# A change to a kernel

A Trainium2 kernel in raw Bass. Each change is traced through the code before it is run; then its result is given, and at the end why.

## The inputs

The reference program's inputs, by name, type and shape:

~~~text
L0_attn_x: float32 [32, 256, 128]
L0_attn_wq: float32 [128, 1024]
L0_attn_wk_down: float32 [128, 64]
L0_attn_wv_down: float32 [128, 64]
L0_attn_wk_up: float32 [32, 128]
L0_attn_wv_up: float32 [32, 128]
L0_attn_wo: float32 [1024, 128]
L0_ffn_switch_w: float32 [128, 8]
L0_ffn_switch_b: float32 [8]
L0_ffn_w1: float32 [8, 128, 512]
L0_ffn_b1: float32 [8, 512]
L0_ffn_w2: float32 [8, 512, 128]
L0_ffn_b2: float32 [8, 128]
L1_attn_w_qkv: float32 [384, 128]
L1_attn_w_out: float32 [128, 128]
L1_attn_b_out: float32 [128]
L1_ffn_w_gate: int32 [384, 128]
L1_ffn_w_up: int32 [384, 128]
L1_ffn_w_down: int32 [128, 384]
L2_attn_ln_gamma: float32 [128]
L2_attn_ln_beta: float32 [128]
L2_attn_W_in: float32 [128, 512]
L2_attn_b_in: float32 [512]
L2_attn_conv_w: float32 [256, 3]
L2_attn_conv_b: float32 [256]
L2_attn_W_delta: float32 [256, 256]
L2_attn_b_delta: float32 [256]
L2_attn_W_out: float32 [256, 128]
L2_attn_b_out: float32 [128]
L2_ffn_W1: float32 [8, 512, 128]
L2_ffn_b1: float32 [8, 512]
L2_ffn_W2: float32 [8, 128, 512]
L2_ffn_b2: float32 [8, 128]
L3_attn_w_in: float32 [256, 128]
L3_attn_b_in: float32 [256]
L3_attn_w_a: float32 [128, 1, 32]
L3_attn_b_a: float32 [128]
L3_attn_w_b: float32 [128, 1, 32]
L3_attn_b_b: float32 [128]
L3_attn_w_out: float32 [128, 256]
L3_attn_b_out: float32 [128]
L3_ffn_wqkv: float32 [2, 128, 1536]
L3_ffn_q_scale: float32 [2, 64]
L3_ffn_k_scale: float32 [2, 64]
L3_ffn_wo: float32 [2, 512, 128]
L3_ffn_ln_g: float32 [2, 128]
L3_ffn_ln_b: float32 [2, 128]
L3_ffn_w1: float32 [2, 128, 682]
L3_ffn_b1: float32 [2, 682]
L3_ffn_w2: float32 [2, 341, 128]
L3_ffn_b2: float32 [2, 128]
~~~

## The kernel

This version passes the check below. Parts that the changes do not touch are left out, as marked.

~~~python
import itertools
from contextlib import ExitStack
from dataclasses import dataclass
import numpy as np
import concourse.bass as bass
from concourse import mybir
F32 = mybir.dt.float32
I32 = mybir.dt.int32
U32 = mybir.dt.uint32
BF16 = mybir.dt.bfloat16
ALU = mybir.AluOpType
ACT = mybir.ActivationFunctionType
AX = mybir.AxisListType
P = 128
B, T = 32, 256
# ... lines 16 to 22 left out
HEADS, N_KV, LAT = 8, 2, 32
# ... lines 24 to 36 left out
        self.inc = (sem, by)
    def at(self, i, n=0):
        first = self.base + (n + 1) * self.by
        return (self.sem, i * (self.per * self.by) + first)
# ... lines 41 to 53 left out
COMPUTE = [
    "mean", "centered", "squared", "variance", "deviation", "logged", "scaled", "normed", "copied",
    "projected", "freed_act", "freed_dve", "scores", "masked", "rowmax", "exps", "turned", "turned_sb",
    "mixed", "rowsum", "widened", "attended", "table", "sumsq", "rnorm", "straight", "crossed", "rotated", "unit",
    "up", "act_a", "act_b", "gated", "down", "silu", "weighed", "added", "prep", "prep_sb",
    "m1", "m2", "m3", "m4", "v1", "v2", "v3", "v4", "v5", "v6", "v7", "v8", "v9", "a1", "a2", "a3",
    "a4", "g1", "g2", "g3", "g4", "g5", "t_add", "first",
    "spread", "spread_sb", "q_ps", "q_sb", "k_ps", "k_sb", "v_ps", "v_sb", "o_ps", "o_sb",
    "v_mixed", "rawmax", "qt_ps", "qt_sb", "kt_ps", "kt_sb", "ot_ps", "ot_sb",
# ... lines 63 to 99 left out
        ps = ctx.enter_context(nc.psum_tensor("banks", [P, 8, C], F32))
# ... lines 101 to 127 left out
    views, at = [], 0
# ... lines 129 to 136 left out
    S = STEPS
# ... lines 138 to 148 left out
    S = STEPS
# ... lines 150 to 182 left out
def layer_norm(nc, ps, m, src, dst, ahead=(), clear=()):
    S, W = STEPS, 4
# ... lines 185 to 241 left out
def norm_pair(nc, ps, m, src, dst, dst2, gb):
    S, R, W = STEPS, 2 * ROUNDS, 4
    with ExitStack() as mem:
# ... lines 245 to 250 left out
        def out_free(c):
            return S["normed" if c % 2 == 0 else "added"].at(0, c // 2)
        with Stage(1, mean=R, squared=R, variance=R, logged=R, deviation=R, centered=R, scaled=R, copied=R, normed=R // 2,
                   added=R // 2, m1=R, m2=R, m3=R, a1=R, a2=R, a3=R, g1=R), nc.Block() as block:
            @block.tensor
            def _(pe):
                for n in range(R + 5):
# ... lines 258 to 264 left out
                    if 0 <= n - 2 < R:
# ... lines 266 to 271 left out
                        mm.then_inc(*S["copied"].inc)
# ... lines 273 to 281 left out
            def _(dve):
                for n in range(R + 4):
# ... lines 284 to 307 left out
                    if n % 2 == 0 and 0 <= n - 3 < R:
                        c = n - 3
                        dve.wait_ge(*S["copied"].at(0, c))
                        dve.tensor_copy(dst[:, tokens(c)], ps[:, 3 + c % 2]).then_inc(*S["added"].inc)
            @block.scalar
            def _(act):
                act.preload_act_table_set("natural_log_exp_and_others")
                for n in range(R + 6):
# ... lines 316 to 320 left out
                    if 0 <= n - 1 < R:
                        c = n - 1
                        act.wait_ge(*S["centered"].at(0, c))
                        if c >= 3:
                            act.wait_ge(*S["copied"].at(0, c - 3))
# ... lines 326 to 336 left out
                    if n % 2 == 1 and 0 <= n - 3 < R:
                        c = n - 3
                        act.wait_ge(*S["copied"].at(0, c))
                        act.activation(dst[:, tokens(c)], ps[:, 3 + c % 2], ACT.Copy).then_inc(*S["normed"].inc)
# ... lines 341 to 358 left out
def shift_in(pool, dst, src, i, u, width, free, parts=2, first=None):
    S = STEPS
# ... lines 361 to 364 left out
        at = (i * (parts * width) + u * width if first is None else first) + b * T
        pool.tensor_copy(dst[0:64, b, :], src[0:64, bass.ds(at, T)])
        last = pool.tensor_copy(dst[64:128, b, 1:T], src[64:128, bass.ds(at, T - 1)])
    last.then_inc(*S["copied"].inc)
# ... lines 369 to 410 left out
    S, R = STEPS, ROUNDS * 2
# ... lines 412 to 414 left out
        both, sb, zeros = buf("ident_switch", P, P + EXPERTS), buf("switch_b", P, EXPERTS), buf("zero_rows", P, 8, P)
# ... lines 416 to 532 left out
def latent_attention(nc, ps, m, w, first_pair, pairs, move, weights):
    S = STEPS
    W = 3 * P
    with ExitStack() as mem:
# ... lines 537 to 544 left out
        def here(i, n, per):
            return there(i, n, per, pairs)
        def pe_scores(pe, i, j):
            u, c, s = j % 8 // 4, j % 4 // 2, j % 2
            pe.wait_ge(*S["exps"].at(i, j - 2))
            if j % 4 == 0:
                pe.wait_ge(*S["k_sb"].at(i, j // 4))
                pe.wait_ge(*S["q_sb"].at(i, j // 4))
# ... lines 553 to 562 left out
                    mm = pe.matmul(bank(ps, b0 + e, 3, P)[64 * h:64 * h + 64, ::2], one[rows, rows],
                                   hide[rows, h:h + 1].to_broadcast([64, 2, P]), start=False, stop=True)
            mm.then_inc(*S["scores"].inc)
        def pe_turn(pe, i, j):
            pe.wait_ge(*S["exps"].at(i, j))
            pe.wait_ge(*S["turned_sb"].at(i, j - 1))
            for e in range(2):
                for k in range(3):
                    mm = pe.transpose(ps[:, 4 + e, k * P:(k + 1) * P], pr[:, j % 2, e, k * P:(k + 1) * P], m["ident"][:])
            mm.then_inc(*S["turned"].inc)
        def pe_mix(pe, i, g):
            u, c = g % 4 // 2, g % 2
            pe.wait_ge(*S["turned_sb"].at(i, 2 * g + 1))
            pe.wait_ge(*S["v_sb"].at(i, g // 2))
            if c == 0:
                pe.wait_ge(*S["attended"].at(i, g // 2 - 1))
            for kb in range(2):
                for r in range(4):
                    mm = pe.matmul(ps[32 * r:32 * r + 32, 6, c * T + kb * P:(c + 1) * T], v[:, u, kb, c * LAT:(c + 1) * LAT],
                                   pt[:, (2 * g + r // 2) % 4, r % 2, kb * T:T + kb * P], start=(kb == 0), stop=(kb == 1))
            mm.then_inc(*S["mixed"].inc)
        def pe_spread(pe, i, n):
            pe.wait_ge(*S["widened"].at(i, n))
            if here(i, n + 2, 2):
                pe.wait_ge(*S["k_sb"].at(i, n + 2))
            for c in range(2):
                for qb in range(2):
                    mm = pe.transpose(ps[:, 7, (2 * c + qb) * P:(2 * c + qb + 1) * P],
                                      wide[:, qb, c * P:(c + 1) * P], m["ident"][:])
            mm.then_inc(*S["spread"].inc)
        def pe_project(pe, i, n, w, name):
            for c in range(2):
                mm = pe.matmul(ps[:, 7, c * T:(c + 1) * T], w(c), xf[:, n % 2], start=True, stop=True)
            mm.then_inc(*S[name].inc)
        def pe_out(pe, i, n):
            pe.wait_ge(*S["attended"].at(i, n))
            for c in range(2):
                mm = pe.matmul(ps[:, 7, 0:T], wv[:, c], ot[:, c], start=(c == 0), stop=(c == 1))
            mm.then_inc(*S["o_ps"].inc)
        def pe_v(pe, i, n):
            for tb in range(2):
                mm = pe.matmul(ps[:, 7, T + tb * 64:T + (tb + 1) * 64], xf[:, n % 2, tb * P:(tb + 1) * P], wvd[:],
                               start=True, stop=True)
            mm.then_inc(*S["v_ps"].inc)
        names = dict(copied=2, scores=8, rowmax=8, exps=8, turned=8, turned_sb=8, mixed=4, rowsum=2, widened=2, spread=2,
                     spread_sb=2, attended=2, q_ps=2, q_sb=2, k_ps=2, k_sb=2, v_ps=2, v_sb=2, o_ps=2, o_sb=2)
        with Stage(pairs, **names), Stage(1, moved0=TOK), nc.Block() as block:
            @block.tensor
            def _(pe):
# ... lines 612 to 623 stand in the diff
                            pe.wait_ge(*S["k_sb"].at(i, u + 1))
                            pe.wait_ge(*S["spread_sb"].at(i, u - 1))
                            pe_project(pe, i, u + 1, lambda c: wq[:, c], "q_ps")
                        if at == 2:
                            if here(i, u + 1, 2):
                                pe.wait_ge(*S["q_sb"].at(i, u + 1))
                            if here(i, u - 1, 2):
                                pe_out(pe, i, u - 1)
                            if here(i, u + 1, 2):
                                pe_v(pe, i, u + 1)
                        if at == 3 and here(i, u + 2, 2):
                            pe.wait_ge(*S["o_sb"].at(i, u - 1))
                            pe.wait_ge(*S["v_sb"].at(i, u + 1))
                            pe.wait_ge(*S["copied"].at(i, u + 2))
                            pe_project(pe, i, u + 2, lambda c: wk[:, c].rearrange("p r l -> p (r l)"), "k_ps")
                written_out(pairs, 1, 1, body)
            @block.gpsimd
            def _(pool):
                tiles = iter(range(TOK))
                for i in range(-1, pairs + 1):
                    for u in range(2):
                        if here(i, u - 1, 2):
                            pool.wait_ge(*S["rowsum"].at(i, u - 1))
                            pool.wait_ge(*S["spread"].at(i, u - 2))
                            pool.tensor_copy(wide[:].rearrange("p q (h l) -> p (q h) l", l=LAT),
                                             rs[:].rearrange("p q h -> p (q h)").unsqueeze(2)
                                             .to_broadcast([P, 2 * HEADS, LAT])).then_inc(*S["widened"].inc)
                        if here(i, u + 2, 2):
                            at = (i * 2 + 2 * first_pair + u + 2) * T
                            pool.wait_ge(*S["v_ps"].at(i, u))
                            pool.tensor_copy(xf[:, u], m["xn"][:, at:at + T]).then_inc(*S["copied"].inc)
                        if here(i, u, 2):
                            for t in itertools.islice(tiles, TOK // (2 * pairs) - 1):
                                move(pool, t)
                            if here(i, u + 1, 2):
                                pool.wait_ge(*S["q_sb"].at(i, u + 1))
                            move(pool, next(tiles))
                pool.wait_ge(*S["moved0"].at(0, TOK - 1))
            @block.sync
            def _(sp):
                for dst, src in weights:
                    sp.dma_start(dst, src).then_inc(S["loaded"].sem, 16)
                sp.wait_ge(S["loaded"].sem, S["loaded"].base + 16 * len(weights))
            @block.scalar
            def _(act):
                act.preload_act_table_set("exp_and_others")
                def exps(i, j):
                    u, c, s = j % 8 // 4, j % 4 // 2, j % 2
                    act.wait_ge(*S["rowmax"].at(i, j))
# ... lines 673 to 682 left out
                def body(i):
                    for t in range(8):
# ... lines 685 to 687 left out
                        if at == 0 and here(i, u - 1, 2):
                            act.wait_ge(*S["spread"].at(i, u - 1))
                            act.wait_ge(*S["attended"].at(i, u - 2))
                            act.activation(rt[:], ps[:, 7], ACT.Copy).then_inc(*S["spread_sb"].inc)
                        if at == 1 and here(i, u + 1, 2):
                            act.wait_ge(*S["q_ps"].at(i, u + 1))
                            act.wait_ge(*S["scores"].at(i, 4 * u - 1))
                            act.activation(qt[:, 1 - u], bank(ps, 7, 2, T), ACT.Copy).then_inc(*S["q_sb"].inc)
                        if at == 2:
                            if here(i, u - 1, 2):
                                act.wait_ge(*S["o_ps"].at(i, u - 1))
                            if here(i, u + 1, 2):
                                act.wait_ge(*S["v_ps"].at(i, u + 1))
                                act.wait_ge(*S["mixed"].at(i, 2 * u - 1))
                                act.activation(v[:, 1 - u], ps[:, 7, T:T + P].rearrange("p (t l) -> p t l", t=2),
                                               ACT.Copy).then_inc(*S["v_sb"].inc)
                            if here(i, u - 1, 2):
                                act.wait_ge(S["first"].sem, PRIME)
                                act.activation(m["s"][:, bass.ds((i * 2 + 2 * first_pair + u - 1) * T, T)], ps[:, 7, 0:T], ACT.Copy)\
# ... lines 707 to 709 left out
            def _(dve):
# ... lines 711 to 717 left out
                def body(i):
                    for t in range(8):
# ... lines 720 to 724 left out
                        if at == 2 and here(i, u - 1, 2):
# ... lines 726 to 728 left out
                            dve.tensor_tensor(ot[:], bank(ps, 6, 2, T), rt[:].rearrange("p (c t) -> p c t", c=2), ALU.mult)\
                                .then_inc(*S["attended"].inc)
# ... lines 731 to 736 left out
                        if at == 3 and here(i, u + 2, 2):
                            dve.wait_ge(*S["k_ps"].at(i, u + 2))
                            dve.wait_ge(*S["scores"].at(i, t))
                            dve.tensor_copy(kt[:, u], bank(ps, 7, 2, T)).then_inc(*S["k_sb"].inc)
# ... lines 741 to 745 left out
    S = STEPS
# ... lines 747 to 752 left out
        before, ones = buf("before", P, P), buf("ones", P, E * TOK)
# ... lines 754 to 847 left out
def expert_tiles(nc, ps, m, r, up_w, down_w, bias2, sorted_x, sorted_y):
    S = STEPS
    G, LAG = TILES // 4, 2
    with ExitStack() as mem:
# ... lines 852 to 854 left out
        with Stage(1, turned=G, copied=G, up=TILES, gated=TILES, act_a=TILES, down=TILES, added=TILES, g1=TILES, g2=TILES,
                   fetched0=G // 3, fetched1=G // 3, fetched2=G // 3, stored0=G // 2, stored1=G // 2), nc.Block() as block:
            @block.sync
            def _(sp):
# ... lines 859 to 862 left out
                for g in range(G):
                    sp.wait_ge(*S["added"].at(0, 4 * g + 3))
# ... lines 865 to 871 left out
            def _(pe):
                def turn(g):
                    pe.wait_ge(*S[f"fetched{g % 3}"].at(0, g // 3))
                    pe.wait_ge(*S["copied"].at(0, g - 1))
# ... lines 876 to 879 left out
                for n in range(TILES + LAG):
                    if n < TILES:
                        pe.wait_ge(*S["g1"].at(0, n))
                        if n % 4 == 0:
                            pe.wait_ge(*S["copied"].at(0, n // 4))
# ... lines 885 to 890 left out
                    if d >= 0:
                        pe.wait_ge(*S["act_a"].at(0, d))
                        pe.wait_ge(*S["g2"].at(0, d))
                        pe.wait_ge(*S["added"].at(0, d - 2))
# ... lines 895 to 901 left out
            def _(pool):
                for n in range(TILES):
                    e = pool.value_load(r["tile"][0:1, n:n + 1], min_val=0, max_val=EXPERTS - 1)
                    pool.wait_ge(*S["added"].at(0, n - 4))
# ... lines 906 to 909 left out
            def _(act):
                act.preload_act_table_set("gelu_apprx_tanh_and_others")
                def take_w1(n):
# ... lines 913 to 915 left out
                    act.activation(w1[:, n % 2], up_w[:, bass.ds(e, 1), :].rearrange("p a b -> p (a b)"), ACT.Copy)\
# ... lines 917 to 924 left out
            def _(dve):
                def keep_turned(g):
                    dve.wait_ge(*S["turned"].at(0, g))
                    dve.wait_ge(*S["up"].at(0, 4 * (g - 1) - 1))
                    dve.tensor_copy(xt[:, g % 2], ps[:, 0]).then_inc(*S["copied"].inc)
                keep_turned(0)
                for n in range(TILES + LAG):
# ... lines 932 to 938 left out
                    if d >= 0:
# ... lines 940 to 942 left out
                        dve.tensor_tensor(ys[:, d // 4 % 2, d % 4], ps[:, 4 + d % 2, 0:P], w2[:, d % 4, FF0:], ALU.add)\
                            .then_inc(*S["added"].inc)
                    if n % 4 == 1 and n // 4 + 1 < G:
                        keep_turned(n // 4 + 1)
def gate_tokens(nc, ps, m, r, got):
    S, R = STEPS, ROUNDS * 2
    with ExitStack() as mem:
        gate = on_chip(nc, mem)("gate", P, 2, C)
        with Stage(R, silu=1, turned=1, weighed=1, added=1), nc.Block() as block:
# ... lines 952 to 968 left out
            def _(dve):
                for c in range(R + 1):
                    if c < R:
                        dve.wait_ge(*S["turned"].at(c, 0))
                        dve.wait_ge(*S["added"].at(c, -2))
                        dve.tensor_tensor(gate[:, c % 2], ps[:, c % 4], m["s"][:, c * C:(c + 1) * C], ALU.mult)\
                            .then_inc(*S["weighed"].inc)
                    if c >= 1:
                        x = m["x"][:, (c - 1) * C:c * C]
                        dve.wait_ge(*S["weighed"].at(c, -1))
                        dve.tensor_tensor(x, x, gate[:, (c - 1) % 2], ALU.add).then_inc(*S["added"].inc)
# ... lines 980 to 982 left out
def linear_attention(nc, ps, m, weights, ahead):
    S, R = STEPS, 2 * ROUNDS
    KV_AT, Q_AT, HEADS_AT, DEN_AT, OUT_AT = 0, 2, 3, 5, 6
    with ExitStack() as mem:
# ... lines 987 to 1001 left out
        with Stage(1, kv_ps=R, q_ps=R, k_exp=R, k_relu=R, v_sb=R, q_exp=R, q_relu=R, k_phi=R, q_phi=R, heads_ps=R,
# ... lines 1003 to 1022 left out
            def _(pe):
                def sum_heads(c):
                    pe.wait_ge(*S["k_phi"].at(0, c))
                    pe.wait_ge(*S["v_sb"].at(0, c))
# ... lines 1027 to 1033 left out
                def project(c):
                    pe.wait_ge(*S["weighed"].at(0, c))
                    pe.wait_ge(*S["o_sb"].at(0, c - 1))
                    pe.matmul(ps[:, OUT_AT], wout[:], y[:, c % 2], start=True, stop=True).then_inc(*S["o_ps"].inc)
                def key_value(c):
                    pe.wait_ge(*S["k_relu"].at(0, c - 1))
                    pe.wait_ge(*S["v_sb"].at(0, c - 1))
# ... lines 1041 to 1044 left out
                def query(c):
                    pe.wait_ge(*S["q_relu"].at(0, c - 1))
                    pe.matmul(ps[:, Q_AT], wq[:, 0:P], m["xn"][:, tokens(c)], start=True, stop=True).then_inc(*S["q_ps"].inc)
# ... lines 1048 to 1072 left out
            def _(act):
                act.preload_act_table_set("exp_and_others")
                act.wait_ge(S["g5"].sem, S["g5"].base + 3)
                def heads(c):
                    act.wait_ge(*S["heads_ps"].at(0, c))
                    act.wait_ge(*S["k_heads"].at(0, c - 2))
                    act.activation(ksum[:, c % 2], ps[:, HEADS_AT, 0:2 * (P + 1)].rearrange("p (b d) -> p b d", b=2)[:, :, P],
                                   ACT.Copy).then_inc(*S["k_sum"].inc)
                    act.wait_ge(*S["k_sum"].at(0, c))
                    act.wait_ge(*S["den_ps"].at(0, c - 2))
                    for b in range(2):
                        last = act.activation(kd[:, c % 2, b], blocks[:], ACT.Copy, scale=ksum[:, c % 2, b:b + 1])
                    last.then_inc(*S["k_heads"].inc)
                def out(c):
                    act.wait_ge(*S["o_ps"].at(0, c))
                    act.activation(m["s"][:, tokens(c)], ps[:, OUT_AT], ACT.Identity, bias=bout[:, 0:1])\
                        .then_inc(*S["o_sb"].inc)
                def features(c):
# ... lines 1091 to 1097 left out
                    act.activation(va[:, c % 2, :, 0:P].rearrange(pair, n=2), both[:, :, :, 1], ACT.Copy)\
                        .then_inc(*S["v_sb"].inc)
                    act.wait_ge(*S["q_ps"].at(0, c))
                    act.wait_ge(*S["q_phi"].at(0, c - 2))
                    act.activation(qe[:, c % 2], ps[:, Q_AT], ACT.Exp).then_inc(*S["q_exp"].inc)
                    act.activation(qr[:, c % 2], ps[:, Q_AT], ACT.Relu).then_inc(*S["q_relu"].inc)
# ... lines 1104 to 1150 left out
def integer_ffn(nc, ps, m, raw, ahead):
    S, R = STEPS, 2 * ROUNDS
    FT = HID1 // P
    OUT_AT = 4
    with ExitStack() as mem:
# ... lines 1156 to 1163 left out
        with Stage(1, prep=2, gate_ps=FT * R, up=FT * R, act_a=FT * R, gated=FT * R, down=FT * R, silu=R, weighed=R,
                   added=R), nc.Block() as block:
# ... lines 1166 to 1169 left out
            def _(pe):
                pe.wait_ge(*S["prep"].at(0, 1))
                for e, c, f in steps():
                    if e >= 0:
# ... lines 1174 to 1176 left out
                        pe.matmul(ps[:, OUT_AT + c % 2], w[:, 2, f * P:(f + 1) * P], hd[:, e % 3], start=(f == 0),
# ... lines 1178 to 1189 left out
            def _(act):
                act.preload_act_table_set("silu_and_others")
                def branch(c):
                    act.wait_ge(*S["down"].at(0, FT * c + FT - 1))
                    act.wait_ge(*S["added"].at(0, c - 2))
                    act.activation(gate[:, c % 2], ps[:, OUT_AT + c % 2], ACT.Silu).then_inc(*S["silu"].inc)
# ... lines 1196 to 1204 left out
            def _(dve):
# ... lines 1206 to 1208 left out
                def add(c):
# ... lines 1210 to 1213 left out
                    dve.tensor_tensor(m["x"][:, tokens(c)], m["x"][:, tokens(c)], gate[:, c % 2], ALU.add)\
                        .then_inc(*S["added"].inc)
# ... lines 1216 to 1238 left out
def scan_mixer(nc, ps, m, weights):
    S, R = STEPS, 2 * ROUNDS
    IT = INNER // P
    E = T + 1
    with ExitStack() as mem:
# ... lines 1244 to 1257 left out
        with Stage(1, prep=3, prep_sb=1, value_ps=R, high_ps=R, padded=R, tapped=R, convolved=R, value=2 * R, gate_ps=2 * R, gate=2 * R, delta_ps=2 * R, tanh=2 * R, delta=2 * R,
                   b_scan=2 * R, swept=2 * R, both=2 * R, fused=2 * R, o_ps=R, added=R), nc.Block() as block:
            @block.tensor
            def _(pe):
# ... lines 1262 to 1287 left out
                def project(c):
                    pe.wait_ge(*S["fused"].at(0, IT * c + 1))
                    pe.wait_ge(*S["added"].at(0, c - 2))
# ... lines 1291 to 1353 left out
            def _(dve):
# ... lines 1355 to 1371 left out
                def out(c):
                    dve.wait_ge(*S["o_ps"].at(0, c))
                    dve.scalar_tensor_tensor(m["s"][:, tokens(c)], ps[:, 6 + c % 2], bout[:, 0:1], m["xn"][:, tokens(c)],
                                             ALU.add, ALU.add).then_inc(*S["added"].inc)
# ... lines 1376 to 1412 left out
def grouped_ffn(nc, ps, m, a):
    S = STEPS
    R = GROUPS // 2
    IT = INTER // P
    with ExitStack() as mem:
# ... lines 1418 to 1422 left out
        with Stage(R, fetched0=4, fetched1=4, m1=2, v1=2, m2=4, silu=4, weighed=4, added=4), nc.Block() as block:
# ... lines 1424 to 1457 left out
            def _(act):
                act.preload_act_table_set("silu_and_others")
                for i in range(R):
                    for k in range(4):
                        act.wait_ge(*S["m2"].at(i, k))
                        act.wait_ge(*S["added"].at(i, k - 2))
# ... lines 1464 to 1466 left out
            def _(dve):
                for i in range(R):
# ... lines 1469 to 1473 left out
                    for k in range(4):
# ... lines 1475 to 1479 left out
                        dve.tensor_tensor(x, x, gate[:, k % 2], ALU.add).then_inc(*S["added"].inc)
# ... lines 1481 to 1504 left out
def conv_mixer(nc, ps, m, weights, ahead):
    S = STEPS
# ... lines 1507 to 1511 left out
    with ExitStack() as mem:
# ... lines 1513 to 1523 left out
        with Stage(R, m1=ZS, a1=ZS, v1=ZS, m2=2 * SETS, v2=2 * SETS, a2=SETS, v3=SETS, v4=OUTS, m3=OUTS, a3=OUTS), \
# ... lines 1525 to 1556 left out
                    for z in range(ZS):
                        act.wait_ge(*S["m1"].at(i, z))
                        act.wait_ge(*S["v1"].at(i, z - 4))
                        act.activation(zb[:, z % 4], ps[:, z % 2, :], ACT.Identity, bias=bi[:, z % 2:z % 2 + 1])\
                            .then_inc(*S["a1"].inc)
                    for g in range(SETS):
                        act.wait_ge(*S["v2"].at(i, 2 * g + 1))
                        act.wait_ge(*S["v3"].at(i, g - 1))
                        act.activation(sg, cc[:, g % 2], ACT.Sigmoid).then_inc(*S["a2"].inc)
                    for k in range(OUTS):
                        act.wait_ge(*S["m3"].at(i, k))
                        act.wait_ge(S["first"].sem, PRIME)
                        act.activation(m["s"][:, bass.ds(i * (SEQS * T) + k * C, C)], ps[:, 6 + k % 2, :],
                                       ACT.Identity, bias=bo[:, 0:1]).then_inc(*S["a3"].inc)
            @block.vector
            def _(dve):
                def add_bias(i, n):
                    dve.wait_ge(*S["m2"].at(i, n))
                    dve.wait_ge(*S["v3"].at(i, n // 2 - 2))
                    dve.tensor_tensor(cc[:, n // 2 % 2, n % 2].rearrange("p (c n) -> p c n", c=CS),
                                      bank(ps, 2 + n % 4, CS, SEQS * K),
                                      bt[:, n % 2, n // 2 * CS:(n // 2 + 1) * CS].unsqueeze(2)
                                      .to_broadcast([P, CS, SEQS * K]), ALU.add).then_inc(*S["v2"].inc)
                def gate(i, g):
                    dve.wait_ge(*S["a2"].at(i, g))
                    for q in range(2):
                        last = dve.tensor_tensor(zt[:, q, g * CS:(g + 1) * CS],
                                                 cc[:, g % 2, q].rearrange("p (c b k) -> p c b k", c=CS, b=SEQS),
                                                 sg[:, 1 - q].rearrange("p (c b k) -> p c b k", c=CS, b=SEQS),
                                                 ALU.mult)
                    last.then_inc(*S["v3"].inc)
                for i in range(R):
                    for z in range(ZS):
                        dve.wait_ge(*S["a1"].at(i, z))
                        seqs = zt[:, z % 2, :, z // 2 * 2:z // 2 * 2 + 2]
                        dve.transpose(seqs.rearrange("p c b k -> p b k c"),
                                      zb[:, z % 4].rearrange("p (b k t) -> p b k t", b=2, k=K)[:, :, :, ::-1])\
                            .then_inc(*S["v1"].inc)
                    for n in range(2 * SETS):
                        add_bias(i, n)
                        if n % 2 and n > 1:
                            gate(i, n // 2 - 1)
                    gate(i, SETS - 1)
                    dve.wait_ge(*S["v3"].at(i, SETS - 1))
                    for k in range(OUTS):
                        dve.wait_ge(*S["m3"].at(i, k - 2))
                        for q in range(2):
                            seqs = zt[:, q, :, 2 * k:2 * k + 2]
                            last = dve.transpose(ob[:, k % 2, q].rearrange("p (b k t) -> p b k t", b=2, k=K),
# ... lines 1606 to 1613 stand in the diff
               (w[2], a["rope"]), (w[3][:, 0], a["L3_ffn_q_scale"][layer].partition_broadcast(P)),
               (w[3][:, 1], a["L3_ffn_k_scale"][layer].partition_broadcast(P))]
def local_attention(nc, ps, m, weights, ahead, ffn_weights, after, out):
    S = STEPS
    QW = HEADS * DH
    R = TOK // 4
    with ExitStack() as mem:
        buf = on_chip(nc, mem)
        wqkv, wo, rope, qks = weights
        tab = buf("rope_scaled", P, 2, 4, DH)
        hide, one = buf("hide", P, 2, 2, P, dt=BF16), buf("ident_bf", P, P, dt=BF16)
        hf, qk, sq = buf("hf", P, 2, 1, T), buf("qk_raw", P, 2, 2 * QW), buf("qk_sq", P, 2 * QW)
        st, tw = buf("qk_rot", P, 4, 2 * QW), buf("qk_cross", P, 2, 2 * QW)
        ss, rn = buf("sumsq", P, 16), buf("rnorm", P, 4, 16)
        qt, kt = buf("qt", P, 2, 4, P), buf("kt", P, 2, 4, T)
        va, vm = buf("v_tok", P, 4, QW), buf("v_mixed", P, QW)
        pr, pt = buf("probs", P, 2, HEADS, P), buf("probs_t", P, 2, C)
        nr, nm = buf("minus_raw", P, HEADS), buf("minus_max", P, 2, HEADS)
        sums, rs = buf("row_sums", P, 2, HEADS), buf("inv_sums", P, HEADS)
        o, ot = buf("attended_tok", P, QW), buf("ot", P, 4, P)
        first_in = (S["loaded"].sem, S["loaded"].base + 16 * len(ahead))
        ffn = gelu_ffn(nc, ps, m, mem, ffn_weights, first_in, R, out,
                       tw[:].rearrange("p k n -> p (k n)"), qk[:].rearrange("p k n -> p (k n)"), sq[:],
                       st[:].rearrange("p k n -> p (k n)"))
        pieces = {(R - 1, 3): (-9, -7), (R, 0): (-7, -4), (R, 1): (-4, -2), (R, 3): (-2, 6 * ROUNDS)}
        def slots(i, slot, eng, program):
            for k in range(4):
                slot(i, k)
                if isinstance(i, int) and (i, k) in pieces:
                    program(eng, *pieces[i, k])
        def here(i, n, per=4):
            return there(i, n, per, R)
        def by_head(x):
            return x.rearrange("p (h d) -> p h d", d=DH)
        def by_half(x):
            return x.rearrange("p (h a d) -> p h a d", a=2, d=DH // 2)
        def misc(k, j):
            return 6 + (len(MISC) * k + j) % 2
        def pe_free(pe, i, k, j):
            u = len(MISC) * k + j - 2
            while u >= -4 * len(MISC):
                k, j = divmod(u, len(MISC))
                name, ahead = MISC[j]
                if here(i, k + ahead):
                    pe.wait_ge(*S[name].at(i, k + ahead))
                    return
# ... lines 1660 to 1667 stand in the diff
                    pe.matmul(bank(ps, b0 + par, 4, P)[64 * w:64 * w + 64], one[rows, rows],
                              hide[rows, tb, w:w + 1].to_broadcast([64, 4, P]), start=True, stop=False)
            keys = kt[:, k // 2].rearrange("p c (w t) -> p c w t", t=WINDOW)
            for c in range(4):
                for par in range(2):
                    rows = slice(64 * par, 64 * par + 64)
                    for w in range(2):
                        if tb == 0:
                            near = keys[rows, c, 0:2]
                        else:
                            near = keys[rows, c, 2:4] if w else keys[rows, c, 2:0:-1]
                        mm = pe.matmul(ps[64 * w:64 * w + 64, b0 + par, c * P:(c + 1) * P],
                                       qt[rows, k % 2, c, 64 * w:64 * w + 64], near, start=False, stop=(c == 3))
            mm.then_inc(*S["scores"].inc)
        def pe_turn(pe, i, k, h):
            pe.wait_ge(*S["exps"].at(i, 2 * k + h))
            if h:
                pe.wait_ge(*S["turned_sb"].at(i, 2 * k))
            for n in range(4):
                mm = pe.transpose(ps[:, 4, n * P:(n + 1) * P], pr[:, k % 2, 4 * h + n], m["ident"][:])
            mm.then_inc(*S["turned"].inc)
        def pe_mix(pe, i, k, h):
            tb = k % 2
# ... lines 1691 to 1696 stand in the diff
                    pe.wait_ge(*S["v_mixed"].at(i, k // 2))
            for n in range(4):
                at = slice((4 * h + n) * DH, (4 * h + n + 1) * DH)
                for w in range(2):
# ... lines 1701 to 1711 stand in the diff
            pe_free(pe, i, k, j)
            n = k + 1
            pe.wait_ge(*S["unit" if name == "kt" else "rotated"].at(i, n))
            for c in range(4):
                first = (name == "kt") * QW + c * P
                mm = pe.transpose(ps[:, misc(k, j), c * P:(c + 1) * P], st[:, n % 4, first:first + P], m["ident"][:])
            mm.then_inc(*S[name + "_ps"].inc)
        per = dict.fromkeys(["q_ps", "k_ps", "v_ps", "q_sb", "k_sb", "v_sb", "squared", "straight", "sumsq", "v1", "logged",
                             "rnorm", "crossed", "rotated", "unit", "qt_ps", "kt_ps", "qt_sb", "kt_sb", "scores",
                             "rawmax", "rowmax", "rowsum", "attended", "ot_ps", "ot_sb", "o_ps", "added"], 4)
        per.update(copied=2, v_mixed=2, exps=8, turned=8, turned_sb=8, mixed=8)
        with Stage(R, **per), Stage(1, **ffn.per), nc.Block() as block:
            @block.sync
            def _(sp):
                fetch(sp, ahead)
                sp.wait_ge(*S["o_ps"].at(R - 1, 3))
                for to, at in after:
                    sp.dma_start(to, at).then_inc(S["loaded"].sem, 16)
                sp.wait_ge(S["loaded"].sem, S["loaded"].base + 16 * (len(ahead) + len(after)))
                ffn.sp(sp)
            @block.gpsimd
            def _(pool):
                pool.memset(hf[:], 0.0).then_inc(S["g5"].sem, 1)
                pool.wait_ge(S["g5"].sem, S["g5"].base + 2)
                for tb in range(2):
                    for w in range(2):
                        pool.tensor_tensor(tab[:, tb, 2 * w], rope[:, tb, 2 * w], qks[:, w], ALU.mult)
                        last = pool.tensor_tensor(
                            tab[:, tb, 2 * w + 1].rearrange("p (a d) -> p a d", a=2),
                            rope[:, tb, 2 * w + 1].rearrange("p (a d) -> p a d", a=2),
                            qks[:, w].rearrange("p (a d) -> p a d", a=2)[:, ::-1], ALU.mult)
                last.then_inc(S["g5"].sem, 1)
                pool.wait_ge(S["g5"].sem, S["g5"].base + 3)
                def cross(i, k, w):
                    n = (k + 2) % 2
                    at = slice(w * QW, (w + 1) * QW)
                    return pool.tensor_tensor(
                        by_half(tw[:, n, at]), by_half(qk[:, n, at])[:, :, ::-1, :],
                        tab[:, n, 2 * w + 1].rearrange("p (a d) -> p a d", a=2).unsqueeze(1)
                        .to_broadcast([P, HEADS, 2, DH // 2]), ALU.mult)
                def slot(i, k):
                    if here(i, k + 1):
                        heads = by_head(st[:, (k + 1) % 4, QW:])
                        pool.wait_ge(*S["rnorm"].at(i, k + 1))
                        pool.wait_ge(*S["rotated"].at(i, k + 1))
                        pool.tensor_tensor(heads, heads, rn[:, (k + 1) % 4, 8:].unsqueeze(2).to_broadcast([P, HEADS, DH]),
                                           ALU.mult).then_inc(*S["unit"].inc)
                    if here(i, k + 2):
                        pool.wait_ge(*S["q_sb"].at(i, k + 2))
                        pool.wait_ge(*S["k_sb"].at(i, k + 2))
                        pool.wait_ge(*S["rotated"].at(i, k))
                        cross(i, k, 0)
                        if here(i, k):
                            pool.wait_ge(*S["rowmax"].at(i, k))
                        cross(i, k, 1).then_inc(*S["crossed"].inc)
                    if k % 2 and here(i, k):
                        pool.wait_ge(*S["v_sb"].at(i, k))
                        pool.wait_ge(*S["mixed"].at(i, 2 * (k - 2) + 1))
                        if here(i, k + 1):
                            pool.wait_ge(*S["unit"].at(i, k + 1))
                        if here(i, k + 2):
                            pool.wait_ge(*S["crossed"].at(i, k + 2))
                        pool.tensor_copy(vm[0:64], va[0:64, k % 4])
                        pool.tensor_copy(vm[64:128], va[64:128, k % 4 - 1]).then_inc(*S["v_mixed"].inc)
                        pool.wait_ge(*S["v_mixed"].at(i, k // 2))
                    if k % 2 == 0 and here(i, k + 4):
                        first = (i * 2 + k // 2 + 2) * T
                        pool.wait_ge(*S["unit"].at(i, k + 1))
                        pool.wait_ge(*S["crossed"].at(i, k + 2))
                        shift_in(pool, hf[:, k // 2], m["xn"], i, 0, T, S["v_ps"].at(i, k + 1), first=first)
                        pool.wait_ge(*S["copied"].at(i, k // 2 + 2))
                written_out(R, 1, 0, lambda i: [slot(i, k) for k in range(4)])
                ffn.pool(pool)
            @block.tensor
            def _(pe):
                def slot(i, k):
                    if here(i, k):
                        pe_scores(pe, i, k)
                    if here(i, k + 1):
                        pe_turn_qk(pe, i, k, QT_AT, "qt")
                    if here(i, k - 3):
                        pe_free(pe, i, k, OUT_AT)
                        for c in range(4):
# ... lines 1795 to 1801 stand in the diff
                        pe_turn_qk(pe, i, k, KT_AT, "kt")
                    if here(i, k + 3):
                        pe_project(pe, i, k, k + 3, K_AT, "k")
                    if here(i, k - 1):
                        pe_turn(pe, i, k - 1, 1)
                    if here(i, k + 1):
                        pe_project(pe, i, k, k + 1, V_AT, "v")
                    if here(i, k - 2):
                        pe_free(pe, i, k, OT_AT)
                        pe.wait_ge(*S["attended"].at(i, k - 2))
                        for c in range(4):
                            mm = pe.transpose(ps[:, misc(k, OT_AT), c * P:(c + 1) * P], o[:, c * P:(c + 1) * P],
                                              m["ident"][:])
                        mm.then_inc(*S["ot_ps"].inc)
                    if here(i, k - 1):
                        pe_mix(pe, i, k - 1, 0)
                        pe_mix(pe, i, k - 1, 1)
                written_out(R, 1, 1, lambda i: slots(i, slot, pe, ffn.pe))
            @block.scalar
            def _(act):
                act.preload_act_table_set("natural_log_exp_and_others")
                def exps(i, k, heads):
                    for head in heads:
                        c, par = divmod(head, 2)
                        last = act.activation(pr[:, k % 2, head], ps[:, 2 * (k % 2) + par, c * P:(c + 1) * P], ACT.Exp,
                                              scale=rn[:, k % 4, head:head + 1], bias=nm[:, k % 2, 4 * par + c:4 * par + c + 1],
                                              accum_out=sums[:, k % 2, head:head + 1])
                    return last
                def slot(i, k):
                    if here(i, k + 1):
                        act.wait_ge(*S["qt_ps"].at(i, k + 1))
                        act.wait_ge(*S["scores"].at(i, k - 1))
                        act.activation(qt[:, (k + 1) % 2], bank(ps, misc(k, QT_AT), 4, P), ACT.Copy)\
                            .then_inc(*S["qt_sb"].inc)
                    if here(i, k + 2):
                        act.wait_ge(*S["k_sb"].at(i, k + 2))
                        act.wait_ge(*S["sumsq"].at(i, k + 1))
                        act.activation(sq[:], qk[:, k % 2], ACT.Square).then_inc(*S["squared"].inc)
                    if here(i, k + 3):
                        act.wait_ge(*S["q_ps"].at(i, k + 3))
# ... lines 1842 to 1848 stand in the diff
                        act.wait_ge(*S["rowsum"].at(i, k - 2))
                        exps(i, k, range(0, 2))
                    if here(i, k + 1):
                        act.wait_ge(*S["kt_ps"].at(i, k + 1))
                        act.wait_ge(*S["scores"].at(i, k - 1))
                        act.activation(kt[:, (k + 1) // 2 % 2, :, (k + 1) % 2 * P:((k + 1) % 2 + 1) * P],
                                       bank(ps, misc(k, KT_AT), 4, P), ACT.Copy).then_inc(*S["kt_sb"].inc)
                    if here(i, k + 3):
                        act.wait_ge(*S["k_ps"].at(i, k + 3))
                        act.activation(qk[:, (k + 3) % 2, QW:], ps[:, misc(k, K_AT)], ACT.Copy).then_inc(*S["k_sb"].inc)
                    if here(i, k):
                        exps(i, k, range(2, 4)).then_inc(*S["exps"].inc)
                    if here(i, k + 2):
                        r = rn[:, (k + 2) % 4]
                        act.wait_ge(*S["v1"].at(i, k + 2))
                        act.wait_ge(*S["rowmax"].at(i, k - 2))
                        act.activation(r, ss[:], ACT.Ln).then_inc(*S["logged"].inc)
                        act.wait_ge(*S["logged"].at(i, k + 2))
                        act.activation(r, r, ACT.Exp, scale=-0.5).then_inc(*S["rnorm"].inc)
                    if here(i, k + 1):
                        act.wait_ge(*S["v_ps"].at(i, k + 1))
                        act.wait_ge(*S["mixed"].at(i, 2 * (k - 2) + 1))
                        act.activation(va[:, (k + 1) % 4], ps[:, misc(k, V_AT)], ACT.Copy).then_inc(*S["v_sb"].inc)
                    if here(i, k - 2):
                        act.wait_ge(*S["ot_ps"].at(i, k - 2))
                        act.wait_ge(*S["o_ps"].at(i, k - 3))
                        act.activation(ot[:], bank(ps, misc(k, OT_AT), 4, P), ACT.Copy).then_inc(*S["ot_sb"].inc)
                    if here(i, k):
                        act.wait_ge(*S["turned"].at(i, 2 * (k - 2) + 1))
                        exps(i, k, range(4, 8)).then_inc(*S["exps"].inc)
                written_out(R, 1, 1, lambda i: slots(i, slot, act, ffn.act))
            @block.vector
            def _(dve):
                dve.tensor_scalar(qks[:, 0], qks[:, 0], 8.0, None, ALU.mult)
                band = m["band"]
                low, high = slice(0, 64), slice(64, P)
                own = [band[low, 0, 0:64], band[high, 0, 64:P]]
                prev = [band[low, 1, 64:P], band[high, 0, 0:64]]
                none = [band[low, 0, 64:P], band[high, 1, 0:64]]
                for h, rows in enumerate((low, high)):
                    for (tb, w), (first, second) in {(0, 0): (own, none), (0, 1): (prev, own), (1, 0): (own, prev),
                                                     (1, 1): (prev, own)}.items():
                        dve.tensor_scalar(hide[rows, tb, w, 0:64], first[h], -1e30, None, ALU.max)
                        dve.tensor_scalar(hide[rows, tb, w, 64:], second[h], -1e30, None, ALU.max)
                dve.tensor_copy(one[:], m["ident"][:]).then_inc(S["g5"].sem, 1)
                dve.wait_ge(S["g5"].sem, S["g5"].base + 3)
                def turned(i, k, h):
                    dve.wait_ge(*S["turned"].at(i, 2 * k + h))
                    dve.wait_ge(*S["mixed"].at(i, 2 * (k - 1) + h))
                    dve.tensor_copy(pt[:, h], ps[:, 4]).then_inc(*S["turned_sb"].inc)
                def slot(i, k):
                    if here(i, k - 2):
# ... lines 1901 to 1905 left out
                        dve.tensor_tensor(by_head(o[:]), bank(ps, 5, HEADS, DH),
                                          rs[:].unsqueeze(2).to_broadcast([P, HEADS, DH]), ALU.mult)\
                            .then_inc(*S["attended"].inc)
# ... lines 1909 to 1920 left out
                    if here(i, k - 3):
# ... lines 1922 to 1924 left out
                        dve.tensor_tensor(xn, xn, ps[:, misc(k, OUT_AT), 0:P], ALU.add).then_inc(*S["added"].inc)
# ... lines 1926 to 1935 left out
                    if here(i, k + 2):
                        n = (k + 2) % 4
                        dve.wait_ge(*S["k_sb"].at(i, k + 2))
                        dve.wait_ge(*S["q_sb"].at(i, k + 2))
                        dve.wait_ge(*S["kt_ps"].at(i, k - 2))
                        for w in range(2):
                            at = slice(w * QW, (w + 1) * QW)
                            last = dve.tensor_tensor(by_head(st[:, n, at]), by_head(qk[:, n % 2, at]),
# ... lines 1944 to 1970 left out
def gelu_ffn(nc, ps, m, mem, weights, ready, LR, out, hs_home, h_home, rows_home, wide_home):
    S, R = STEPS, 2 * ROUNDS
    FT = 3
    OUT_AT, ROWS_AT, BACK_AT = 7, 0, 1
# ... lines 1975 to 1996 left out
    def pool_program(pool):
# ... lines 1998 to 2000 left out
        for n in range(R + 1):
            if n < R:
# ... lines 2003 to 2005 left out
                pool.wait_ge(*S["added"].at(n, 3))
# ... lines 2007 to 2012 left out
    def pe_program(pe, lo, hi):
        for e, c, f in steps(lo, hi):
# ... lines 2015 to 2020 left out
            if e == -2:
                pe.wait_ge(*S["turned_sb"].at(LR - 1, 7))
                pe.wait_ge(*S["attended"].at(LR - 1, 3))
                pe.wait_ge(*S["ot_sb"].at(LR - 1, 3))
                pe.wait_ge(*S["added"].at(LR - 1, 3))
# ... lines 2026 to 2039 left out
            if e >= 0:
# ... lines 2041 to 2043 left out
                pe.matmul(ps[:, OUT_AT], w2[:, f], hd[:, e % 3], start=(f == 0), stop=(f == FT - 1))\
# ... lines 2045 to 2090 left out
    def dve_program(dve, lo, hi):
# ... lines 2092 to 2101 left out
        def add(c):
# ... lines 2103 to 2105 left out
            dve.scalar_tensor_tensor(xn, ps[:, OUT_AT], b2[:, 0:1], xn, ALU.add, ALU.add).then_inc(*S["t_add"].inc)
# ... lines 2107 to 2187 left out
~~~

## The check

Each version is built for the chip and then run in the instruction-level simulator with its race detector on. The run must end, and the outputs must be finite and agree with the reference within bounds. A version can fail by a data race, a semaphore race, a deadlock, NaN or inf, wrong values, a read of memory that it has not written, or a refusal by the build. The simulator fills memory that was never written with NaN and refuses most reads of bytes that still belong to an earlier tile. The race detector takes semaphore waits and drains, with what follows from them, as order. Queue order serves between TensorE's matmuls and transposes, except in the row-tile case below; on another engine it does not order a compute instruction's write after an earlier compute instruction's read, whatever the distance. It also counts as data races, when nothing orders them, two engines on one PSUM bank and 32-partition quadrant, reads included; two matmuls from different row tiles of one tiling mode into one bank and quadrant; and two Pool instructions in which different Q7 cores both read or both write the same 16 partitions, the cores being counted from each operand's start partition. A wait on an engine's compute instruction covers its earlier compute instructions. Most reads of SBUF or PSUM bytes last written under another tensor's name are refused, padding included.

## Change 1, to the kernel above

~~~diff
--- before.py
+++ after.py
@@ -612,12 +612,12 @@
                 def body(i):
                     for t in range(8):
                         u, at = t // 4, t % 4
+                        if t % 2 == 0 and here(i, t // 2 - 2, 4):
+                            pe_mix(pe, i, t // 2 - 2)
                         if here(i, t + 1, 8):
                             pe_scores(pe, i, t + 1)
                         if here(i, t - 1, 8):
                             pe_turn(pe, i, t - 1)
-                        if t % 2 and here(i, (t - 3) // 2, 4):
-                            pe_mix(pe, i, (t - 3) // 2)
                         if at == 0 and here(i, u - 1, 2):
                             pe_spread(pe, i, u - 1)
                         if at == 1 and here(i, u + 1, 2):
@@ -1606,8 +1606,8 @@
                                                  seqs.rearrange("p c b k -> p b k c"))
                         last.then_inc(*S["v4"].inc)
         S["loaded"].base += 16 * len(ahead)
-MISC = [("qt_sb", 1), ("added", -3), ("q_sb", 3), ("kt_sb", 1), ("k_sb", 3), ("v_sb", 1), ("ot_sb", -2)]
-QT_AT, OUT_AT, Q_AT, KT_AT, K_AT, V_AT, OT_AT = range(7)
+MISC = [("qt_sb", 1), ("added", -3), ("kt_sb", 1), ("k_sb", 3), ("v_sb", 1), ("ot_sb", -2)]
+QT_AT, OUT_AT, KT_AT, K_AT, V_AT, OT_AT = range(6)
 def local_weights(area, a, layer):
     w = carve(area, (QKV,), (4, P), (2, 4, DH), (2, DH))
     return w, [(w[0], a["L3_ffn_wqkv"][layer]), (w[1], a["L3_ffn_wo"][layer].rearrange("(c p) o -> p c o", p=P)),
@@ -1660,8 +1660,6 @@
                 u -= 2
         def pe_scores(pe, i, k):
             tb, b0 = k % 2, 2 * (k % 2)
-            if not here(i, k + 2):
-                pe.wait_ge(*S["qt_sb"].at(i, k))
             for par in range(2):
                 rows = slice(64 * par, 64 * par + 64)
                 for w in range(2):
@@ -1691,6 +1689,8 @@
             if h:
                 pe.wait_ge(*S["turned_sb"].at(i, 2 * k + 1))
             else:
+                if here(i, k + 4):
+                    pe.wait_ge(*S["q_sb"].at(i, k + 4))
                 if not here(i, k + 1):
                     pe.wait_ge(*S["v_sb"].at(i, k))
                 if tb:
@@ -1701,11 +1701,18 @@
                     mm = pe.matmul(ps[64 * w:64 * w + 64, 5, at], pt[:, h, n * P + 64 * w:n * P + 64 * w + 64],
                                    vm[:, at] if tb and not w else va[:, k % 4, at], start=True, stop=True)
             mm.then_inc(*S["mixed"].inc)
+        def pe_project_q(pe, i, k):
+            n = k + 3
+            if here(i, k - 2):
+                pe.wait_ge(*S["attended"].at(i, k - 2))
+            else:
+                pe.wait_ge(*S["q_sb"].at(i, n - 1))
+            pe.wait_ge(*S["copied"].at(i, n // 2))
+            pe.matmul(ps[:, 5], hf[:, n // 2 % 2, 0, n % 2 * P:(n % 2 + 1) * P], wqkv[:, 0:QW], start=True, stop=True)\
+                .then_inc(*S["q_ps"].inc)
         def pe_project(pe, i, k, n, j, name):
             pe_free(pe, i, k, j)
             w = "qkv".index(name) * QW
-            if name == "q":
-                pe.wait_ge(*S["copied"].at(i, n // 2))
             pe.matmul(ps[:, misc(k, j)], hf[:, n // 2 % 2, 0, n % 2 * P:(n % 2 + 1) * P], wqkv[:, w:w + QW],
                       start=True, stop=True).then_inc(*S[name + "_ps"].inc)
         def pe_turn_qk(pe, i, k, j, name):
@@ -1795,7 +1802,7 @@
                             mm = pe.matmul(ps[:, misc(k, OUT_AT), 0:P], wo[:, c], ot[:, c], start=(c == 0), stop=(c == 3))
                         mm.then_inc(*S["o_ps"].inc)
                     if here(i, k + 3):
-                        pe_project(pe, i, k, k + 3, Q_AT, "q")
+                        pe_project_q(pe, i, k)
                     if here(i, k - 1):
                         pe_turn(pe, i, k - 1, 0)
                     if here(i, k + 1):
@@ -1842,7 +1849,7 @@
                         act.wait_ge(*S["squared"].at(i, k + 1))
                         act.wait_ge(*S["straight"].at(i, k + 1))
                         act.wait_ge(*S["crossed"].at(i, k + 1))
-                        act.activation(qk[:, (k + 3) % 2, 0:QW], ps[:, misc(k, Q_AT)], ACT.Copy).then_inc(*S["q_sb"].inc)
+                        act.activation(qk[:, (k + 3) % 2, 0:QW], ps[:, 5], ACT.Copy).then_inc(*S["q_sb"].inc)
                     if here(i, k):
                         act.wait_ge(*S["rowmax"].at(i, k))
                         act.wait_ge(*S["turned"].at(i, 2 * (k - 2)))
~~~

### Trace

1. Hunks in order.
 - Hunk 1 (`latent_attention`): `pe_mix(g)` moves from the end of odd slot t = 2g+3 to the head of even slot t = 2g+4. It touches bank 6, `pt` and `v`.
 - Hunk 2: `MISC` loses `("q_sb", 3)`; the indices become 0 to 5, so banks 6 and 7 are dealt out anew.
 - Hunk 3: `pe_scores` loses its conditional `qt_sb` wait.
 - Hunk 4: `pe_mix` of `local_attention` gains a wait on `q_sb`.
 - Hunk 5: `pe_project_q` writes bank 5; the generic `pe_project` loses `copied`.
 - Hunk 6: the call is replaced.
 - Hunk 7: ACT reads `ps[:, 5]`.

2. Hunk 1, coverage. With t = 0, 2, 4, 6 the argument `t // 2 - 2` is -2, -1, 0, 1, four groups per i. `written_out(pairs, 1, 1, body)` adds a trip at each end, so at i = pairs the values -2 and -1 give the last pair's groups 2 and 3. At i = 0, t = 0 and 2 fall before the first pair and `here` is false. Every group runs once, in order.

3. Can the moved mix block? It waits `turned_sb(2g+1)`. `pe_turn(2g+2)` in slot 2g+3 already waits `turned_sb(j - 1)`, the same count. For c == 0, g = 2u, slot 4u+4, it waits `attended(u-1)`; `pe_out` waited for that in slot 4u+2. `v_sb(u)` comes from `pe_v` in slot 4(u-1)+2. None of these needs a later TensorE instruction.

4. Does anyone need `mixed(g)` before slot 2g+4 can be reached? DVE's `attended(u-1)` needs group 2u-1, now at the head of slot 4u+2; `pe_out(u-1)`, its consumer on TensorE, is later in that slot. ACT's `v_sb(u+1)` waits `mixed(2u-1)` at `at == 2`, and `pe_v(u+1)` is also after the mix. `spread_sb(u-1)` waits `attended(u-2)`, which needs group 2u-3, in slot 4u-2; the spread is in slot 4u. Reuse of `pt` slot j % 4 by j = 2g+4 follows `pe_turn(2g+4)` in slot 2g+5, after the mix in the queue. The DVE lines for that copy are left out, but a wait for `mixed(g)` there is met in time. No cycle.

5. Did the old mix position carry waits that its neighbours used? At slot 4u+1 `pe_project` follows, with its own waits on `k_sb(u+1)` and `spread_sb(u-1)`, enough for bank 7. At slot 4u+3 the k projection waits `o_sb(u-1)`, `v_sb(u+1)` and `copied`. Scores and turn carry their own waits on `exps` and `turned_sb`. Nothing is lost; bank 6 still passes from `attended(u-1)` to group 2u.

6. Hunk 2. `misc` is now 6 + (6k + j) % 2, so bank 6 holds qt, kt, v and bank 7 holds out, k, ot in each slot. The TensorE slot issues qt, out, (q), kt, k, v, ot: the order of `MISC`. By hand in slot k: kt has u = 6k, entry `("qt_sb", 1)`, waits `qt_sb(k+1)`. k has u = 6k+1, waits `added(k-3)`. v waits `kt_sb(k+1)`. ot waits `k_sb(k+3)`. The next qt waits `v_sb(k+1)`, the next out `ot_sb(k-2)`. Missing users are stepped over in twos on the same bank. The printed readers call `misc` with the same names, `OUT_AT` on DVE included.

7. Hunk 3: is scores(k) still after `qt_sb(k)`? The kt transpose of slot k-1 runs under `here(i, k)` and waits `qt_sb(k)` by step 6; there is no longer a tail case without it. The v projection of slot k-1, under the same condition, waits `kt_sb(k)`. For the score banks, `pe_turn(k-2, 1)` in slot k-1 waits the second `exps` of k-2, and `exps` follows `rowmax`. The removed wait is redundant, through the last slot.

8. Other data that TensorE reads on the strength of `pe_free`. `out` in slot k+1 reads `ot` of k-2 after waiting `ot_sb(k-2)`. `pe_mix(k)` reads `va` of k: the qt turn in slot k waits `v_sb(k)` if k+1 exists, otherwise the explicit wait does. Bank 4 is freed by `turned_sb` waits inside turn and mix, untouched.

9. Bank 5, writer by writer. Slot k: `pe_project_q` for n = k+3; ACT reads it; then `pe_mix(k-1)` writes; DVE's `attended(k-1)` reads in its slot k+1.
 - q over mix(k-2): `attended(k-2)` is waited, the full DVE read.
 - mix(k-1) over q: h = 0 waits `q_sb` at (k-1)+4 = k+3, exactly that copy; h = 1 follows in the queue.
 - mix(k-1) over `attended(k-2)`: the ot transpose earlier in the slot still waits it.
 - q over the previous q when `here(i, k-2)`: mix(k-2) in slot k-1 had waited `q_sb(k+2)`.

10. First trips. At i = -1, k = 1, n = 4 there is global token block 0; `q_sb.at(-1, 3)` evaluates to the base, already met. At k = 2 and 3, then i = 0, k = 0 and 1, the else branch waits the previous `q_sb`. In slot 1 mix(0) waits `q_sb(4)`; in slot 2 block 5 waits `attended(0)`. Last: q stops at i = R-1, k = 0, n = 3, and mix(-1) of that slot waits `q_sb(3)`; later mixes have the ot transposes' `attended` waits.

11. `copied`. `pe_project_q` waits it at `n // 2`; K of the same n follows in the same slot and V two slots later, so both are covered. `shift_in` waits `v_ps(k+1)`, the last reader of that `hf` half.

12. Does waiting `attended(k-2)` earlier close a cycle? That instruction is near the head of DVE's slot k, after unseen lines 1901 to 1905. Its input mix(k-2) ends TensorE's slot k-1. The visible work ahead of it on DVE, in slot k-1, takes `q_sb(k+1)`, `k_sb(k+1)` and `kt_ps(k-3)`, all from TensorE slots up to k-1. ACT's `q_sb(k+3)` waits `squared`, `straight` and `crossed` of k+1, work of slot k-1; Pool's `crossed(k+1)` waits `rowmax(k-1)`. None needs TensorE beyond q in slot k. DVE lines 1926 to 1935 and 1944 to 1970 are not visible.

13. K no longer waits `q_sb(k+3)`. Its destination bank 7 is guarded by step 6, and ACT copies q before K in one queue, after the waits that free `qk`. Both halves go to different columns.

14. Legality. Bank 5 receives 512 fp32 columns, one full 2 KiB bank, with `start=True`; the Trainium skill's PSUM page says such a matmul clears the bank's written bits. Mixes are all single start-stop matmuls, so no open group is harmed. ACT may read PSUM. The FFN's entry still waits `attended`, `ot_sb` and `added` explicitly; its earlier pieces' lines are left out.

15. Weighing. No fault was found on the printed lines. The riskiest new access is q's write to bank 5 between two mixes; `pe.wait_ge(*S["attended"].at(i, k - 2))` and `pe.wait_ge(*S["q_sb"].at(i, k + 4))` close both sides. Residual risk lies in the unseen DVE lines. The forecast is a pass.

Verdict before the run: it passes the check (chance of passing: 87 in 100).

### Result

The version passed the check. It also gave the right result on a Trainium2 chip.

## Why change 1 passed

A near version failed with a data race:

~~~text
PsumBankConflict: PSUM bank conflict (core 0): Activation READ(banks) and the earlier PE WRITE(banks) both use PSUM bank 5, partitions 0-31, and nothing orders them: the earlier instruction is PE instruction #4749 and engine Activation is only synchronized with PE instructions through #4747.
Prior Instruction I-20074 :  PE Matmult wait:S[copied]>=131 out=[dt.float32@banks_set+2560:[[4096, 128], [1, 512]]] in=[dt.float32@weights_set:[[2688, 128], [1, 512]], dt.float32@hf_21_set+128:[[512, 128], [1, 128]]] start_tensor_calc=True stop_tensor_calc=True tile_size=(128, 128) tile_position=(0, 0)  update:S[q_ps]++1
[cut]
~~~

From that version to this one:

~~~diff
--- before.py
+++ after.py
@@ -1661,6 +1661,4 @@
         def pe_scores(pe, i, k):
             tb, b0 = k % 2, 2 * (k % 2)
-            if not here(i, k):
-                pe.wait_ge(*S["qt_sb"].at(i, k))
             for par in range(2):
                 rows = slice(64 * par, 64 * par + 64)
@@ -1706,5 +1704,8 @@
         def pe_project_q(pe, i, k):
             n = k + 3
-            pe.wait_ge(*S["attended"].at(i, k - 2))
+            if here(i, k - 2):
+                pe.wait_ge(*S["attended"].at(i, k - 2))
+            else:
+                pe.wait_ge(*S["q_sb"].at(i, n - 1))
             pe.wait_ge(*S["copied"].at(i, n // 2))
             pe.matmul(ps[:, 5], hf[:, n // 2 % 2, 0, n % 2 * P:(n % 2 + 1) * P], wqkv[:, 0:QW], start=True, stop=True)\
~~~

Q now shares bank 5 with the mixes, so each Q matmul must come after ACT's copy of the previous Q as well as after DVE's `attended` read. In the steady state `pe_mix` waits `q_sb` at its `k + 4`, and the next Q waits `attended` at `k - 2`. Before mixes exist, neither holds the second Q back.

The else branch closes that gap: `pe.wait_ge(*S["q_sb"].at(i, n - 1))`. At i = -1, k = 2, n = 5 it asks for `q_sb.at(-1, 4)`, base - 4 + 5 = base + 1, the first copy.

The near version had only the `attended` wait, whose count there is already met. Its message names a Q matmul into `banks_set+2560` (5 × 512) reading `hf_21_set+128`, which fits n = 5. ACT was ordered only through #4747, and #4749 is two PE instructions later: likely Q of n = 4, K of n = 4, Q of n = 5. The removed `qt_sb` wait of the near version was dead, since `pe_scores` runs only under `here(i, k)`.

The deciding rule, that two engines may not use one bank and quadrant unordered, stands in the message and the Trainium skill's PSUM page. The chip run of the near version: not run.

The trace in hindsight. Steps 9 and 10 decided it: step 9 orders the mixes against Q and step 10 runs the first trips, where "the else branch waits the previous `q_sb`" is the very wait that the near version lacked. The counts hold: `q_sb.at(-1, 3)` is the base, and block 5 in slot 2 waits `attended(0)`. No step that the verdict rests on is false. Step 1's "end of odd slot" is loose, since the projections follow the old mix there, as step 5 says; and step 3's `pe_turn(2g+2)` does not exist for the very last group, where the mix's own `turned_sb` wait serves. Steps 4, 12 and 14 left doubts on unprinted DVE and FFN lines. The pass shows no deadlock or race from them in this version.

To carry over. When a new producer is put on a PSUM bank that other steps of a software pipeline use, check the first trips, where a wait on a later stage's earlier block is already met and orders nothing, and find the wait that covers the previous reader there.
